# A change to a kernel

A Trainium2 kernel in raw Bass. Each change is traced through the code before it is run; then its result is given, and at the end why.

## The inputs

From the reference program:

~~~python
kernel_name = 'mk_macaron_d2_jaxref_r4_8c5c6d'
~~~

The reference program's inputs, by name, type and shape:

~~~text
L0_attn_x: float32 [8, 512, 256]
L0_attn_wq: float32 [256, 256]
L0_attn_wk: float32 [256, 256]
L0_attn_wv: float32 [256, 256]
L0_attn_in_proj_w: float32 [768, 256]
L0_attn_in_proj_b: float32 [768]
L0_attn_out_w: float32 [256, 256]
L0_attn_out_b: float32 [256]
L0_ffn_Wg: float32 [256, 8]
L0_ffn_W1: float32 [8, 256, 1024]
L0_ffn_b1: float32 [8, 1024]
L0_ffn_W2: float32 [8, 1024, 256]
L0_ffn_b2: float32 [8, 256]
L1_attn_w_q: float32 [16, 256, 64]
L1_attn_w_k: float32 [16, 256, 64]
L1_attn_w_v: float32 [16, 256, 64]
L1_attn_w_o: float32 [1024, 256]
L1_ffn_gate_w: float32 [16, 256]
L1_ffn_w1: float32 [16, 256, 128]
L1_ffn_w2: float32 [16, 128, 256]
L1_ffn_w3: float32 [16, 256, 128]
L1_ffn_ws1: float32 [256, 256]
L1_ffn_ws2: float32 [256, 256]
L1_ffn_ws3: float32 [256, 256]
~~~

## The kernel

This version passes the check below. Parts that the changes do not touch are left out, as marked.

~~~python
import concourse.bass as bass
from concourse import mybir
from contextlib import ExitStack
import numpy as np
F32 = mybir.dt.float32
F32R = mybir.dt.float32r
BF16 = mybir.dt.bfloat16
I32 = mybir.dt.int32
ALU = mybir.AluOpType
ACT = mybir.ActivationFunctionType
AX = mybir.AxisListType
ds = bass.ds
P = 128
TOK, D = 4096, 256
NT = TOK // P
KC = D // P
GT = 4
GTOK = GT * P
# ... lines 19 to 21 left out
E0, CAP, FF = 8, 1024, 1024
FC = FF // P
CC = CAP // P
SEG = P // E0
ROUNDS, WAYS, HOT = 14, 3, 8
ROW = D + E0
# ... lines 28 to 30 left out
        self.eng, self.sem, self.base, self.n = eng, sem, 0, 0
# ... lines 32 to 49 left out
        last = dve.bn_stats(stats[:, t], xs[:, t])
# ... lines 51 to 90 left out
    def sem(self, name):
        return self.nc.alloc_semaphore(name=f"{self.tag}_{name}")
def ffn0_route(nc, tag, x_in, x_out, rows, wg, const, idx):
    with ExitStack() as ctx:
        pool = Pools(nc, ctx, tag)
        sb, ps, sem = pool.sb, pool.ps, pool.sem
# ... lines 97 to 102 left out
        wg_sb = sb("wg", [P, KC, E0])
        logit = sb("logit", [P, E0, NT])
        gate = sb("gate", [P, NT, E0])
# ... lines 106 to 116 left out
        slot_i, col_i, row_i = (sb(n, [P, 2, E0, SEG], I32) for n in ("slot_i", "col_i", "row_i"))
        col_f = sb("col_f", [P, 2, E0, SEG])
        iota8 = sb("iota8", [P, CC])
        iota_b = sb("iota_b", [P, P], BF16)
        row_b = sb("row_b", [P, 2, E0, SEG], BF16)
        hot_c = sb("hot_c", [P, 2 * E0 * SEG, CC])
        ids = sb("ids", [P, 2 * E0 * SEG, 2 * CC], BF16)
# ... lines 124 to 126 left out
        minus_row = sb("minus_row", [P, 2, E0, SEG])
        id_sb = sb("id_sb", [P, E0, 2 * CC])
        tp = ps("tp", [P, 2, 2, 512])
        lg = ps("lg", [P, NT, E0])
        lt = ps("lt", [P, 512])
        sm = ps("sm", [P, 512])
        idp = ps("idp", [P, E0, 2 * CC])
# ... lines 134 to 147 left out
        before = const[:, C_TRI:C_TRI + P]
        CHUNKS = ((0, 2), (2, 5), (5, NG))
        block = ctx.enter_context(nc.Block())
        GROUPS = [(e, h, s0) for e in range(E0) for h in range(2) for s0 in range(0, SEG, HOT)]
# ... lines 152 to 179 left out
        def _(act):
            for g in range(NG):
# ... lines 182 to 184 left out
                for k in range(KC):
                    last = act.activation(xT[:, g % 2, k], tp[:, g % 2, k], ACT.Copy)
# ... lines 187 to 190 left out
            act.activation(gate[:], gate[:], ACT.Copy, scale=0.5).then_inc(gate_ready, 1)
            act.wait_ge(rows_ready, 1)
            for n, (e, h, s0) in enumerate(by_act):
# ... lines 194 to 202 left out
                act.activation(hot_a[:, n % 2], away[:], ACT.Relu, scale=-1.0, bias=const[:, C_POW:C_POW + 1]).then_inc(act_hot, 1)
        @block.tensor
        def _(pe):
# ... lines 206 to 234 left out
            pe.matmul(sm[:, 128:129], const[0:1, C_POW:C_POW + 1].to_broadcast([1, P]),
# ... lines 236 to 247 left out
            def place_ids(group, rows):
                e, h, s0 = group
                for n in range(HOT):
                    col = h * E0 * SEG + e * SEG + s0 + n
# ... lines 252 to 264 left out
        def _(dve):
# ... lines 266 to 313 left out
            st.link(dve.scalar_tensor_tensor(cand[:], ways, units[:, 0:1], lo[:].to_broadcast([P, WAYS]), ALU.mult, ALU.add))
            base = st.n
            with dve.Fori(0, ROUNDS) as i:
# ... lines 317 to 321 left out
                st.link(dve.tensor_scalar(got[:], sm[:, 0:WAYS], CAP - 0.5, None, ALU.is_ge, ALU.add, accum_out=many[:]))
                st.link(dve.scalar_tensor_tensor(lo[:], many[:], units[:, ds(i, 1)], lo[:], ALU.mult, ALU.add))
                st.link(dve.scalar_tensor_tensor(cand[:], ways, units[:, ds(i + 1, 1)], lo[:].to_broadcast([P, WAYS]),
                                                 ALU.mult, ALU.add))
            st.enter(ROUNDS * 3 + base)
            st.link(dve.tensor_scalar(high[:], lo[:], units[:, ROUNDS - 1:ROUNDS], None, ALU.add))
            st.mark(dve.tensor_scalar(over[:], lk[:], high[:], None, ALU.is_ge))
            st.mark(dve.tensor_scalar(ge[:], lk[:], lo[:], None, ALU.is_ge))
            st.wait()
            st.link(dve.tensor_tensor(tie[:], ge[:], over[:], ALU.subtract))
            st.mark(dve.tensor_tensor_scan(pre_over[:], over[:], over[:], 0.0, ALU.add, ALU.bypass))
            st.link(dve.tensor_tensor_scan(pre_tie[:], tie[:], tie[:], 0.0, ALU.add, ALU.bypass))
            dve.tensor_copy(tot2[:, 0:1], pre_over[:, 2 * P - 1:2 * P])
            dve.tensor_copy(tot2[:, 1:2], pre_tie[:, 2 * P - 1:2 * P]).then_inc(dve_for_pe, 1)
            dve.wait_ge(pe_done, 4)
            st.link(dve.tensor_copy(offs[:], sm[:, 0:4]))
            st.link(dve.tensor_tensor(off_tie[:], offs[:, 1:2], offs[:, 2:3], ALU.add))
            st.mark(dve.scalar_tensor_tensor(pre_over[:], pre_over[:], offs[:, 0:1], over[:], ALU.add, ALU.mult))
            st.link(dve.scalar_tensor_tensor(pre_tie[:], pre_tie[:], off_tie[:], tie[:], ALU.add, ALU.mult))
            dve.tensor_tensor(place[:], pre_over[:], pre_tie[:], ALU.add).then_inc(dve_for_pe, 1)
            dve.wait_ge(pe_done, 5)
            flat = lambda a: a[:].rearrange("p h e s -> p (h e s)")
            st.link(dve.tensor_scalar(flat(slot_i), lt[:, 0:2 * P], -1.0, None, ALU.add))
            st.mark(dve.tensor_scalar(flat(col_i), flat(slot_i), 7, None, ALU.arith_shift_right))
            st.link(dve.tensor_scalar(flat(row_i), flat(slot_i), 127, None, ALU.bitwise_and))
            st.mark(dve.tensor_copy(flat(col_f), flat(col_i)))
            dve.tensor_copy(flat(row_b), flat(row_i))
            dve.tensor_scalar(flat(minus_row), flat(row_i), -1.0, None, ALU.mult).then_inc(rows_ready, 1)
            st.mark(dve.tensor_copy(iota8[:], const[:, C_IOTA:C_IOTA + CC]))
            st.link(dve.tensor_copy(iota_b[:], const[:, C_IOTA:C_IOTA + P]))
            n_col = 2 * E0 * SEG
            st.link(dve.tensor_tensor(hot_c[:], flat(col_f).unsqueeze(2).to_broadcast([P, n_col, CC]),
                                      iota8[:].unsqueeze(1).to_broadcast([P, n_col, CC]), ALU.is_equal))
            st.mark(dve.tensor_scalar(ids[:, :, 0:CC], hot_c[:], const[:, C_PART:C_PART + 1], None, ALU.mult))
            for h in range(2):
                tiles = const[:, C_TILE:C_TILE + NT].rearrange("p (s h) -> p h s", h=2)[:, h]
                hv = lambda a: a.rearrange("p (h e s) c -> p h e s c", h=2, e=E0)[:, h]
                for e in range(E0):
                    last = dve.tensor_tensor(hv(ids[:, :, CC:2 * CC])[:, e], hv(hot_c[:])[:, e],
                                      tiles.unsqueeze(2).to_broadcast([P, SEG, CC]), ALU.mult)
            last.then_inc(dve_for_pe, 1)
            for n, group in enumerate(by_dve):
                if n >= 2:
                    dve.wait_ge(hot_used, n - 1)
                e, h, s0 = group
                each = row_b[:, h, e, s0:s0 + HOT].unsqueeze(2).to_broadcast([P, HOT, P])
                dve.tensor_tensor(hot_r[:, n % 2], iota_b[:].unsqueeze(1).to_broadcast([P, HOT, P]), each,
                                  ALU.is_equal).then_inc(hot_ready, 1)
            dve.wait_ge(hot_used, len(by_dve))
            dve.wait_ge(act_used, len(by_act))
            st.link(dve.tensor_copy(id_sb[:], idp[:]))
            dve.scalar_tensor_tensor(idx[:], id_sb[:, :, CC:2 * CC], float(P), id_sb[:, :, 0:CC],
                                     ALU.mult, ALU.add)
def ffn0_experts(nc, tag, rows, x_out, w1, b1, w2, b2, const, idx):
    with ExitStack() as ctx:
        pool = Pools(nc, ctx, tag)
        sb, ps, sem = pool.sb, pool.ps, pool.sem
        HALF = CAP // GTOK
        N = HALF * FC
        LAG, RING = 2, 4
        WCOL = KC * FF + FC * D
        PAIRS = CC // 2
        SPLIT_AT = (2, 3, 4, 5, 7, 9, 11, 13)
        TURN_AT = (8, 10, 12, 14)
        WS = len(SPLIT_AT)
        WP = WCOL // WS
        raw = sb("raw", [P, 2, WCOL])
        w_hi, w_lo = sb("w_hi", [P, 2, WCOL], F32R), sb("w_lo", [P, 2, WCOL], F32R)
        b1_sb = sb("b1", [P, 2, FC])
        b2_sb = sb("b2", [P, E0, D])
        xg = sb("xg", [P, CC, ROW])
        gates = sb("gates", [P, 2, CC])
        x_hi, x_lo = sb("x_hi", [P, 2, KC, CAP], F32R), sb("x_lo", [P, 2, KC, CAP], F32R)
        hid = sb("hid", [P, 2, GTOK])
        h_hi, h_lo = sb("h_hi", [P, RING, GTOK], F32R), sb("h_lo", [P, RING, GTOK], F32R)
        y = sb("y", [P, HALF, GT, D])
        h_ps = ps("h_ps", [P, 2, 512])
        t_ps = ps("t_ps", [P, 2, 512])
        o_ps = ps("o_ps", [P, HALF, GT, D])
        b1_in = [sem("b1_in0"), sem("b1_in1")]
# ... lines 402 to 407 stand in the diff
        w2_done, y_sum, y_ready, added = sem("w2_done"), sem("y_sum"), sem("y_ready"), [sem("added0"), sem("added1")]
        w1v = w1.rearrange("e (k p) f -> e p k f", p=P)
        w2v = w2.rearrange("e (f p) d -> e p f d", p=P)
        ident = const[:, C_ID:C_ID + P]
        block = ctx.enter_context(nc.Block())
        def w1_of(part, b, k, f):
            return part[:, b, k * FF + f * P:k * FF + (f + 1) * P]
        def w2_of(part, b, f):
            return part[:, b, KC * FF + f * D:KC * FF + (f + 1) * D]
        def loads_of(e, b):
            return 16 * (e // 2 + 1) if isinstance(e, int) else e * 8 + (8 if b else 16)
        def later(e):
            return not isinstance(e, int) or e > 0
        def over_experts(eng, body):
            body(0, 0, True)
            with eng.Fori(0, E0 // 2 - 1) as i:
                body(i * 2 + 1, 1, True)
                body(i * 2 + 2, 0, True)
            body(E0 - 1, 1, False)
        @block.sync
        def _(sp):
            def weights(e, b):
                sp.dma_start(raw[:, b, 0:KC * FF].rearrange("p (k f) -> p k f", k=KC), w1v[e]).then_inc(w_in[b], 16)
                sp.dma_start(raw[:, b, KC * FF:WCOL].rearrange("p (f d) -> p f d", f=FC), w2v[e]).then_inc(w_in[b], 16)
            def bias(e, b):
                sp.dma_start(b1_sb[:, b], b1[e]).then_inc(b1_in[b], 16)
            weights(0, 0)
            bias(0, 0)
            sp.dma_start(b2_sb[:], b2.rearrange("(o e) d -> o e d", o=1).to_broadcast([P, E0, D])).then_inc(b2_in, 16)
            weights(1, 1)
            bias(1, 1)
            for e in range(2, E0):
                sp.wait_ge(w_lo_done, (e - 1) * WS)
                weights(e, e % 2)
                if e > 2:
                    sp.wait_ge(hid_ready, (e - 2) * N)
                    bias(e - 1, (e - 1) % 2)
            sp.wait_ge(hid_ready, (E0 - 2) * N)
            bias(E0 - 1, (E0 - 1) % 2)
        @block.gpsimd
        def _(gp):
            def gather(e):
                for c in range(CC):
                    gp.indirect_dma_start(out=xg[:, c], out_offset=None, in_=rows,
                                          in_offset=bass.IndirectOffsetOnAxis(ap=idx[:, e, c:c + 1], axis=0)).then_inc(gathered[c // 2], 16)
            def gather_next(e):
                gp.wait_ge(t_ready, e * PAIRS)
# ... lines 455 to 466 stand in the diff
            gather_next(1)
            for e in range(E0):
                scatter(e, 0)
                if e + 2 < E0:
                    gather_next(e + 2)
                scatter(e, 1)
            for g in range(HALF):
                gp.wait_ge(added[g], E0 * 16 * GT)
        @block.tensor
        def _(pe):
            def transposes(e, j):
                pe.wait_ge(gathered[j], e * 32 + 32)
                if j >= 2 or later(e):
                    pe.wait_ge(x_lo_done, e * PAIRS + (j - 1))
                for c in range(2):
                    for k in range(KC):
                        last = pe.transpose(t_ps[:, j % 2, (k * 2 + c) * P:(k * 2 + c + 1) * P],
                                            xg[:, 2 * j + c, k * P:(k + 1) * P], ident)
                last.then_inc(t_ready, 1)
            def up(e, b, n):
                g, f = divmod(n, FC)
                if f == 0:
                    pe.wait_ge(x_lo_done, e * PAIRS + PAIRS // HALF * (g + 1))
                if n == 0:
                    pe.wait_ge(w_lo_done, e * WS + WS)
                if n >= 2 or later(e):
                    pe.wait_ge(hid_ready, e * N + (n - 1))
                for k in range(KC):
                    cols = slice(g * GTOK, (g + 1) * GTOK)
                    last = mm3(pe, h_ps[:, n % 2], w1_of(w_hi, b, k, f), w1_of(w_lo, b, k, f),
                               x_hi[:, b, k, cols], x_lo[:, b, k, cols], k == 0, k == KC - 1)
# ... lines 498 to 503 stand in the diff
                for t in range(GT):
# ... lines 505 to 511 stand in the diff
                    if n >= LAG:
                        down(e, b, n - LAG)
                    elif later(e):
                        down(e - 1, 1 - b, N + n - LAG)
                    if isinstance(e, int) and e == 0 and n in (0, 2):
                        transposes(0, 2 + n // 2)
                    if more and n in TURN_AT:
                        transposes(e + 1, TURN_AT.index(n))
            for j in range(PAIRS // HALF):
                transposes(0, j)
            over_experts(pe, body)
            for n in range(N - LAG, N):
                down(E0 - 1, 1, n)
        @block.scalar
        def _(act):
            def split_w(e, b, m):
                if m == 0:
                    act.wait_ge(w_in[b], 2 * loads_of(e, b))
                    if not isinstance(e, int) or e > 1:
                        act.wait_ge(w2_done, (e - 1) * N)
                cols = slice(m * WP, (m + 1) * WP)
                act.activation(w_hi[:, b, cols], raw[:, b, cols], ACT.Copy).then_inc(w_hi_done, 1)
            def split_x(e, b, j):
                act.wait_ge(t_ready, e * PAIRS + (j + 1))
                act.activation(x_hi[:, b, :, j * 2 * P:(j + 1) * 2 * P], t_ps[:, j % 2].rearrange("p (k c) -> p k c", k=KC),
                               ACT.Copy).then_inc(x_hi_done, 1)
            def scale_y(e, b, g):
                act.wait_ge(y_sum, e * HALF + (g + 1))
                for t in range(GT):
                    last = act.activation(y[:, g, t], y[:, g, t], ACT.Copy, scale=gates[:, b, g * GT + t:g * GT + t + 1])
                last.then_inc(y_ready, 1)
            def body(e, b, more):
                act.wait_ge(b1_in[b], loads_of(e, b))
                for n in range(N):
                    act.wait_ge(h_ready, e * N + (n + 1))
                    if n >= 2 or later(e):
                        act.wait_ge(hid_lo, e * N + (n - 1))
                    f = n % FC
                    act.activation(hid[:, n % 2], h_ps[:, n % 2], ACT.Gelu, bias=b1_sb[:, b, f:f + 1]).then_inc(hid_ready, 1)
                    act.wait_ge(hid_ready, e * N + (n + 1))
                    if n >= RING or later(e):
                        act.wait_ge(w2_done, e * N + (n + 1 - RING))
                    act.activation(h_hi[:, n % RING], hid[:, n % 2], ACT.Copy).then_inc(hid_hi, 1)
                    if more and n in SPLIT_AT:
                        split_w(e + 1, 1 - b, SPLIT_AT.index(n))
                    if isinstance(e, int) and e == 0 and n in (0, 2):
                        split_x(0, 0, 2 + n // 2)
                    if more and n in TURN_AT:
                        split_x(e + 1, 1 - b, TURN_AT.index(n))
                    if n == LAG and later(e):
                        scale_y(e - 1, 1 - b, 1)
                    if n == FC + LAG:
                        scale_y(e, b, 0)
            for m in range(WS):
                split_w(0, 0, m)
# ... lines 567 to 573 stand in the diff
                dve.wait_ge(w_hi_done, e * WS + (m + 1))
                cols = slice(m * WP, (m + 1) * WP)
                dve.tensor_tensor(w_lo[:, b, cols], raw[:, b, cols], w_hi[:, b, cols].bitcast(F32), ALU.subtract).then_inc(w_lo_done, 1)
            def split_x(e, b, j):
                dve.wait_ge(x_hi_done, e * PAIRS + (j + 1))
                cols = slice(j * 2 * P, (j + 1) * 2 * P)
                dve.tensor_tensor(x_lo[:, b, :, cols], t_ps[:, j % 2].rearrange("p (k c) -> p k c", k=KC),
                                  x_hi[:, b, :, cols].bitcast(F32), ALU.subtract).then_inc(x_lo_done, 1)
            def take_gates(e, b):
                for j in range(PAIRS):
                    dve.wait_ge(gathered[j], e * 32 + 32)
                if not isinstance(e, int) or e > 1:
                    dve.wait_ge(y_ready, (e - 1) * HALF)
                gate = xg[:, :, D + e] if isinstance(e, int) else xg[:, :, ds(e + D, 1)].rearrange("p c o -> p (c o)")
                dve.tensor_copy(gates[:, b], gate).then_inc(gates_done, 1)
            def b2_of(e):
                return b2_sb[:, e].unsqueeze(1) if isinstance(e, int) else b2_sb[:, ds(e, 1)]
            def add_b2(e, b, g):
                dve.wait_ge(w2_done, e * N + (g + 1) * FC)
                if later(e):
                    dve.wait_ge(added[g], e * (16 * GT))
                dve.tensor_tensor(y[:, g], o_ps[:, g], b2_of(e).to_broadcast([P, GT, D]), ALU.add).then_inc(y_sum, 1)
            def body(e, b, more):
                for n in range(N):
                    dve.wait_ge(hid_hi, e * N + (n + 1))
                    dve.tensor_tensor(h_lo[:, n % RING], hid[:, n % 2], h_hi[:, n % RING].bitcast(F32), ALU.subtract).then_inc(hid_lo, 1)
                    if more and n in SPLIT_AT:
                        split_w(e + 1, 1 - b, SPLIT_AT.index(n))
                    if isinstance(e, int) and e == 0 and n in (0, 2):
                        split_x(0, 0, 2 + n // 2)
                    if isinstance(e, int) and e == 0 and n == 3:
                        take_gates(0, 0)
                    if more and n in TURN_AT:
                        split_x(e + 1, 1 - b, TURN_AT.index(n))
                    if n == LAG and later(e):
                        add_b2(e - 1, 1 - b, 1)
                    if n == FC + LAG:
                        add_b2(e, b, 0)
                    if more and n == FC + 1:
                        take_gates(e + 1, 1 - b)
            for m in range(WS):
                split_w(0, 0, m)
            for j in range(PAIRS // HALF):
# ... lines 617 to 623 stand in the diff
HCOL = 2 * INTER
UCOL = KC * HCOL + D
COLS, BODY = 144, 8
TWO, TURN = 2, BODY // 2
TILE_STEPS = COLS // TWO
AHEAD = BODY
RAW, TAKE, BY_POOL = 4, 8, 12
CHUNKS = ((0, 2), (2, 5), (5, NG))
LOGIT = 2 * E1
CODE = 134 * P
def moe(nc, tag, x_in, x_out, xn_rows, o_rows, picks, here, gate_w, w1, w3, w2, const):
    with ExitStack() as ctx:
        pool = Pools(nc, ctx, tag, 512)
        sb, ps, sem = pool.sb, pool.ps, pool.sem
        big = sb("big", [P, 16 * NT * E1])
        w_hi, w_lo = sb("w_hi", [P, E1 * UCOL], F32R), sb("w_lo", [P, E1 * UCOL], F32R)
        raw, zw_hi, zw_lo = sb("raw", [P, RAW, UCOL]), sb("zw_hi", [P, SHARED * UCOL], F32R), sb("zw_lo", [P, SHARED * UCOL], F32R)
        xh, xl = sb("xh", [P, 2 * KC * GTOK], F32R), sb("xl", [P, 2 * KC * GTOK], F32R)
        xg = sb("xg", [P, BODY, D])
        s1, hid = sb("s1", [P, GTOK]), sb("hid", [P, GTOK])
        hh, hl = sb("hh", [P, SHARED * GTOK], F32R), sb("hl", [P, SHARED * GTOK], F32R)
        stats = sb("stats", [P, NT, 6])
        mean, var, rstd, shift, tmp = (sb(n, [P, NT]) for n in ("mean", "var", "rstd", "shift", "tmp"))
        half = sb("half", [P, NT], I32)
        gw, gw_hl = sb("gw", [P, KC, E1]), sb("gw_hl", [P, KC, P], F32R)
        best = sb("best", [P, NT, 8])
        r1, r2 = sb("r1", [P, NT]), sb("r2", [P, NT])
        g1, g2 = sb("g1", [P, NT, EG]), sb("g2", [P, NT, EG])
        less, ones, chosen = (sb(n, shape, BF16) for n, shape in (("less", [P, P]), ("ones", [P, P]), ("chosen", [P, NT * E1])))
        count_i, tiles_i = sb("count_i", [P, E1], I32), sb("tiles_i", [P, E1], I32)
        tiles, ends, starts, diagonal, own_end = (
            sb(n, [P, w]) for n, w in (("tiles", E1), ("ends", E1), ("starts", E1), ("diagonal", E1), ("own_end", 1)))
        iota_b = sb("iota_b", [P, COLS], BF16)
        tile_no = sb("tile_no", [P, AHEAD + COLS + BODY])
        passed = sb("passed", [P, AHEAD + COLS + BODY], BF16)
        ids, ids_i = sb("ids", [P, NT]), sb("ids_i", [P, NT], I32)
        place_i, row_i, col_i, back = (sb(n, [P, NT, TOPK], I32) for n in ("place_i", "row_i", "col_i", "back"))
        row, minus_row, col, coef = (sb(n, [P, NT, TOPK]) for n in ("row", "minus_row", "col", "coef"))
        slots, token_i = sb("slots", [P, COLS]), sb("token_i", [P, COLS], I32)
        owner = sb("owner", [P, AHEAD + COLS + BODY])
        N_WORDS = (AHEAD + COLS + BODY) // 8
        part_f, part_i = sb("part_f", [P, 2 * N_WORDS]), sb("part_i", [P, 2 * N_WORDS], I32)
        words = sb("words", [P, N_WORDS], I32)
        pa, ph, pt, po = (ps(n, [P, 2, 512]) for n in ("pa", "ph", "pt", "po"))
        loaded = [sem(f"loaded{g}") for g in range(NG)]
        c_loaded, own, norm_ready, xn_dve, xn_act, xn_stored = (
            sem(n) for n in ("c_loaded", "own", "norm_ready", "xn_dve", "xn_act", "xn_stored"))
        a_ready, a_hi_done, a_lo_done = sem("a_ready"), sem("a_hi_done"), sem("a_lo_done")
        gw_ready, lg_ready, lg_out, lg_back, soft_in, soft_out = (
            sem(n) for n in ("gw_ready", "lg_ready", "lg_out", "lg_back", "soft_in", "soft_out"))
        chosen_ready, ranked, passed_ready, owned, hot_ready, hot_used, ids_ready, token_ready, words_ready = (
            sem(n) for n in ("chosen_ready", "ranked", "passed_ready", "owned", "hot_ready", "hot_used", "ids_ready", "token_ready",
                             "words_ready"))
        w_in, w_hi_done, w_lo_pool, w_lo_dve = [sem(f"w_in{b}") for b in range(RAW)], sem("w_hi_done"), sem("w_lo_pool"), sem("w_lo_dve")
        gathered = [sem(f"gathered{s}") for s in range(TURN)]
        t_ready, x_hi_done, x_lo_done, h_ready, s1_ready, hid_ready = (
            sem(n) for n in ("t_ready", "x_hi_done", "x_lo_done", "h_ready", "s1_ready", "hid_ready"))
        ht_ready, h_hi_done, h_lo_done, o_ready, y_act, y_dve = (
            sem(n) for n in ("ht_ready", "h_hi_done", "h_lo_done", "o_ready", "y_act", "y_dve"))
        rows_ready, away_ready, hot_act = sem("rows_ready"), sem("away_ready"), sem("hot_act")
        factored, picks_out = sem("factored"), sem("picks_out")
        stored = [sem("stored0"), sem("stored1")]
        xs_in = [sem(f"xs_in{b}") for b in range(4)]
        xn_in = [sem("xn_in0"), sem("xn_in1")]
        z_ready, zx_hi, zx_lo, zh_ready, zs_ready, zhid_ready, zh_hi, zh_lo, zo_ready, po_free = (
            sem(f"z{n}") for n in ("t", "x_hi", "x_lo", "h", "s", "hid", "h_hi", "h_lo", "o", "po"))
        taken = [sem(f"taken{s}") for s in range(TAKE)]
        used, out_stored = sem("used"), [sem(f"out_stored{b}") for b in range(4)]
        xv = x_in.rearrange("(t p) d -> p t d", p=P)
        ov = x_out.rearrange("(t p) d -> p t d", p=P)
        nv = xn_rows.rearrange("(t p) d -> p t d", p=P)
        rv = o_rows.rearrange("(p c) d -> p c d", p=P)
        ident = const[:, C_ID:C_ID + P]
        xs = big[:].rearrange("p (t d) -> p t d", d=D)
        table = lambda n: big[:, n * NT * E1:(n + 1) * NT * E1].rearrange("p (t e) -> p t e", e=E1)
        lg, q2, pre, total, before, keep_t, keep = (table(n) for n in (0, 1, 2, 4, 5, 6, 7))
        sc, q, order, each = (table(n) for n in (8, 9, 10, 11))
        y = big[:, 0:BODY * D].rearrange("p (s d) -> p s d", d=D)
        takes = w_hi[:, 0:TAKE * TOPK * D].bitcast(F32).rearrange("p (s k d) -> p s k d", s=TAKE, d=D)
        xr = [part.rearrange("p (t d) -> p t d", d=D) for at in (12, 14, 0, 2) for part in (big[:, at * NT * E1:(at + 2) * NT * E1],)]
# ... lines 704 to 971 left out
        def _(act):
            def copy(out, in_, ready):
                act.activation(out, in_, ACT.Copy).then_inc(ready, 1)
# ... lines 975 to 979 left out
            def norm(g):
# ... lines 981 to 983 left out
                for t in range(g * GT + 2, g * GT + GT):
                    last = act.activation(xs[:, t], xs[:, t], ACT.Identity, scale=rstd[:, t:t + 1], bias=shift[:, t:t + 1])
# ... lines 986 to 991 left out
            def step(j, u, _):
# ... lines 993 to 1009 left out
                if within(j, 4) and u % 2 == 0:
# ... lines 1011 to 1014 left out
                    act.activation(y[:, TWO * s:TWO * s + TWO], po[:, s % 2].rearrange("p (m d) -> p m d", d=D),
                                   ACT.Copy).then_inc(y_act, 2)
# ... lines 1017 to 1035 left out
            def hot_rows():
                act.wait_ge(rows_ready, 1)
                for n in range(NT // 2):
# ... lines 1039 to 1047 left out
                    act.activation(hot_row[:, t % 3], away[:].rearrange("p (k c) -> p k c", k=TOPK), ACT.Relu, scale=-1.0,
# ... lines 1049 to 1086 left out
        def _(dve):
            st = Steps(dve, own)
            wide = lambda a: a[:].unsqueeze(2).to_broadcast([P, NT, E1])
# ... lines 1090 to 1121 left out
            def choose():
# ... lines 1123 to 1138 left out
                mine = g1[:].unsqueeze(3).to_broadcast([P, NT, EG, EG])
                other = g1[:].unsqueeze(2).to_broadcast([P, NT, EG, EG])
# ... lines 1141 to 1148 left out
                st.link(dve.tensor_tensor(by_group(q), by_group(sc), g1[:].unsqueeze(3).to_broadcast([P, NT, EG, E1 // EG]), ALU.mult))
# ... lines 1150 to 1152 left out
                fourth = best[:, :, TOPK - 1:TOPK].to_broadcast([P, NT, E1])
# ... lines 1154 to 1161 left out
            def places():
# ... lines 1163 to 1173 left out
                st.link(dve.scalar_tensor_tensor(by_expert(before), starts[:].unsqueeze(2).to_broadcast([P, E1, NT]), float(P),
# ... lines 1175 to 1188 left out
            def lists():
                for t in range(NT):
                    if t >= 3:
                        dve.wait_ge(hot_used, t - 2)
                    if t % 2 == 0:
                        dve.tensor_tensor(hot_row[:, t % 3], iota_b[:, 0:P].unsqueeze(1).to_broadcast([P, TOPK, P]),
                                          row[:, t].unsqueeze(2).to_broadcast([P, TOPK, P]), ALU.is_equal)
# ... lines 1196 to 1203 left out
            def owners():
# ... lines 1205 to 1208 left out
                st.link(dve.tensor_tensor(of_four, of_four, sixteenths.unsqueeze(1).to_broadcast([P, 2 * N_WORDS, 4]), ALU.mult))
# ... lines 1210 to 1343 left out
def attention0(nc, tag, x_in, x_out, wq, wk, wv, wqi, wki, wvi, b_in, b_row, wo, rope, mask, const):
    SCALE = DK0 ** -0.5
    with ExitStack() as ctx:
        pool = Pools(nc, ctx, tag)
        sb, ps, sem = pool.sb, pool.ps, pool.sem
        WC = KC * D
# ... lines 1350 to 1456 left out
        def _(sp):
# ... lines 1458 to 1468 left out
            sp.dma_start(rows_b[:], b_row.rearrange("(o n) d -> o n d", o=1).to_broadcast([P, 2, D])).then_inc(b_vec_in, 16)
# ... lines 1470 to 1650 left out
        def _(act):
            def copy(out, in_, done, **more):
                act.activation(out, in_, ACT.Copy, **more).then_inc(done, 1)
# ... lines 1654 to 1729 left out
            copy(w_hi[:, 3], raw[:, 3], wh_done, scale=SCALE)
# ... lines 1731 to 1745 left out
        def _(gp):
# ... lines 1747 to 1759 left out
            def batch(b, buf, first, last_one):
# ... lines 1761 to 1765 left out
                gp.tensor_tensor(x_res[:], x_res[:], rows_b[:, 1].unsqueeze(1).to_broadcast([P, GT, D]), ALU.add).then_inc(xb_ready, 1)
# ... lines 1767 to 1773 left out
        def _(dve):
# ... lines 1775 to 1829 left out
            def maxima_out(quad, par, b, before):
# ... lines 1831 to 1834 left out
                each = nm[:, par].unsqueeze(2).to_broadcast([P, QT, 2, 4])
                st.link(dve.tensor_copy(out[:, :, :, 0:4], each))
                dve.tensor_tensor(out[:, :, :, 4:8], each, out[:, :, :, 0:4].bitcast(F32), ALU.subtract).then_inc(nm_ready, 1)
            def do(job, b, buf):
# ... lines 1839 to 1855 left out
                elif kind == "v2":
# ... lines 1857 to 1859 left out
                    row = rows_b[:, 0].rearrange("p (o h i) -> p o h i", o=1, i=DK0).to_broadcast([P, 2, H0, DK0])
# ... lines 1861 to 1863 left out
                elif kind == "zt":
# ... lines 1865 to 1871 left out
                    dve.tensor_tensor(z[:, :, c:c + 4 * DK0].rearrange("p t (g i) -> p t g i", g=4), each[:, :, :, 0:DK0],
                                      inv[:, m % 2].unsqueeze(3).to_broadcast([P, QT, 4, DK0]), ALU.mult).then_inc(m_done[bank(job, b)], 1)
# ... lines 1874 to 1961 left out
def attention1(nc, tag, x_in, x_out, o_rows, picks, wq, wk, wv, wo, const):
    SCALE = DK1 ** -0.5
    with ExitStack() as ctx:
        pool = Pools(nc, ctx, tag, 256)
        sb, ps, sem = pool.sb, pool.ps, pool.sem
        WC = H1 * DK1
        HALF = WC // 2
# ... lines 1969 to 1977 left out
        v = sb("v", [P, 2, QT, HALF])
# ... lines 1979 to 1989 left out
        picks_in, added, taken = sem("picks_in"), sem("added"), [[sem(f"taken{b}{n}") for n in range(2)] for b in range(2)]
# ... lines 1991 to 2056 left out
        def _(pe):
# ... lines 2058 to 2076 left out
            def project_v(hf, t, place, b):
                take(place, b)
                for k in range(KC):
                    c = k * WC + hf * HALF
                    last = mm3(pe, m_ps, x_hi[:, k, t * P:(t + 1) * P], x_lo[:, k, t * P:(t + 1) * P],
                               w_hi[2][:, c:c + HALF], w_lo[2][:, c:c + HALF], k == 0, k == KC - 1)
# ... lines 2083 to 2192 left out
        def _(act):
            def copy(out, in_, done, scale=1.0):
                act.activation(out, in_, ACT.Copy, scale=scale).then_inc(done, 1)
# ... lines 2196 to 2280 left out
        def _(gp):
            one = const[:, C_POW:C_POW + 1].unsqueeze(2).unsqueeze(3).to_broadcast([P, QT, 2, DK1])
            def widen(pair, buf):
                gp.wait_ge(inv_ready, pair + 1)
                each = inv[:, buf].rearrange("p (h t) -> p t h", h=2).unsqueeze(3).to_broadcast([P, QT, 2, DK1])
                gp.tensor_tensor(wide[:, buf], each, one, ALU.mult).then_inc(wide_ready, 1)
            def fetch(k, b, first):
# ... lines 2288 to 2291 left out
                for t in range(GT):
                    if k >= 2 and t % 2 == 0:
                        gp.wait_ge(added, b * 2 * TOPK + ((k - 2) * 2 + t // 2 + 1))
# ... lines 2295 to 2319 left out
        def _(dve):
# ... lines 2321 to 2330 left out
            def add_rows(k, half_n, b):
# ... lines 2332 to 2334 left out
                if k:
                    dve.wait_ge(added, b * 2 * TOPK + ((k - 1) * 2 + half_n + 1))
# ... lines 2337 to 2340 left out
                last.then_inc(added, 1)
# ... lines 2342 to 2367 left out
            def next_norm(pr, s, b):
# ... lines 2369 to 2371 left out
                if (pr, s) == (4, 2):
                    dve.wait_ge(added, b * 2 * TOPK + 2 * TOPK)
# ... lines 2374 to 2479 left out
def program(nc, x, wg, w1, b1, w2, b2, wq, wk, wv, wqi, wki, wvi, b_in, b_row, wo, rope, mask,
# ... lines 2481 to 2486 left out
    with ExitStack() as ctx:
# ... lines 2488 to 2494 left out
        def ffn0(tag, x_in, x_out):
            with ExitStack() as held:
                idx = held.enter_context(nc.sbuf_tensor(f"{tag}_idx", [P, E0, CC], I32))
# ... lines 2498 to 2535 left out
def kernel(L0_attn_x, L0_attn_wq, L0_attn_wk, L0_attn_wv, L0_attn_in_proj_w, L0_attn_in_proj_b, L0_attn_out_w,
# ... lines 2537 to 2545 left out
    both = lambda w, s: np.concatenate([a(w), a(s).reshape(D, 2, P).transpose(1, 0, 2)])
    arrays = {
# ... lines 2548 to 2550 left out
        "b1": a(L0_ffn_b1).reshape(E0, FC, P).transpose(0, 2, 1),
# ... lines 2552 to 2576 left out
    taken = {name: nc.dram_tensor(f"{name}_dram", array.shape, F32, kind="ExternalInput").ap() for name, array in arrays.items()}
# ... lines 2578 to 2581 left out
~~~

## The check

Each version is built for the chip and then run in the instruction-level simulator with its race detector on. The run must end, and the outputs must be finite and agree with the reference within bounds. A version can fail by a data race, a semaphore race, a deadlock, NaN or inf, wrong values, a read of memory that it has not written, or a refusal by the build. The simulator fills memory that was never written with NaN and refuses most reads of bytes that still belong to an earlier tile.

## Change 1, to the kernel above

~~~diff
--- before.py
+++ after.py
@@ -402,6 +402,7 @@
         w_in = [sem("w_in0"), sem("w_in1")]
         w_hi_done, w_lo_done = sem("w_hi_done"), sem("w_lo_done")
         b2_in = sem("b2_in")
+        end_done, end_sum, end_ready = sem("end_done"), sem("end_sum"), sem("end_ready")
         gathered, gates_done = [sem(f"gathered{j}") for j in range(PAIRS)], sem("gates_done")
         t_ready, x_hi_done, x_lo_done = sem("t_ready"), sem("x_hi_done"), sem("x_lo_done")
         h_ready, hid_ready, hid_hi, hid_lo = sem("h_ready"), sem("hid_ready"), sem("hid_hi"), sem("hid_lo")
@@ -455,12 +456,16 @@
                 gp.wait_ge(gates_done, e)
                 gather(e)
             def scatter(e, g):
-                gp.wait_ge(y_ready, e * HALF + g + 1)
+                in_end = (e, g) == (E0 - 1, HALF - 1)
+                if not in_end:
+                    gp.wait_ge(y_ready, e * HALF + g + 1)
                 if g == 0 and e > 0:
                     for half_ in range(HALF):
                         gp.wait_ge(added[half_], e * 16 * GT)
                 for t in range(GT):
                     c = g * GT + t
+                    if in_end:
+                        gp.wait_ge(end_ready, t + 1)
                     gp.indirect_dma_start(out=x_out, out_offset=bass.IndirectOffsetOnAxis(ap=idx[:, e, c:c + 1], axis=0),
                                           in_=y[:, g, t], in_offset=None, compute_op=ALU.add).then_inc(added[g], 16)
             gather(0)
@@ -498,6 +503,7 @@
                 last.then_inc(h_ready, 1)
             def down(e, b, n):
                 g, f = divmod(n, FC)
+                in_end = isinstance(e, int) and e == E0 - 1 and n == N - 1
                 pe.wait_ge(hid_lo, e * N + (n + 1))
                 if f == 0 and later(e):
                     pe.wait_ge(y_sum, (e - 1) * HALF + (g + 1))
@@ -505,7 +511,9 @@
                     cols = slice(t * P, (t + 1) * P)
                     last = mm3(pe, o_ps[:, g, t], h_hi[:, n % RING, cols], h_lo[:, n % RING, cols],
                                w2_of(w_hi, b, f), w2_of(w_lo, b, f), f == 0 and t % 2 == 0, f == FC - 1)
-                last.then_inc(w2_done, 1)
+                    if in_end and t < GT - 1:
+                        last.then_inc(end_done, 1)
+                last.then_inc(end_done if in_end else w2_done, 1)
             def body(e, b, more):
                 for n in range(N):
                     up(e, b, n)
@@ -567,7 +575,9 @@
             for j in range(PAIRS // HALF):
                 split_x(0, 0, j)
             over_experts(act, body)
-            scale_y(E0 - 1, 1, 1)
+            for t in range(GT):
+                act.wait_ge(end_sum, t + 1)
+                act.activation(y[:, 1, t], y[:, 1, t], ACT.Copy, scale=gates[:, 1, GT + t:GT + t + 1]).then_inc(end_ready, 1)
         @block.vector
         def _(dve):
             def split_w(e, b, m):
@@ -617,7 +627,10 @@
                 split_x(0, 0, j)
             dve.wait_ge(b2_in, 16)
             over_experts(dve, body)
-            add_b2(E0 - 1, 1, 1)
+            dve.wait_ge(added[1], (E0 - 1) * (16 * GT))
+            for t in range(GT):
+                dve.wait_ge(end_done, t + 1)
+                dve.tensor_tensor(y[:, 1, t], o_ps[:, 1, t], b2_sb[:, E0 - 1], ALU.add).then_inc(end_sum, 1)
 E1, TOPK, EG, TOPG = 16, 4, 4, 2
 SHARED = 2
 INTER = 128
~~~

### Trace

1. The diff, hunk by hunk.
- Hunk 1 allocates three semaphores: `end_done`, `end_sum`, `end_ready`.
- Hunk 2, `scatter` on GpSimd: for (e, g) = (7, 1) the wait on `y_ready` is replaced by `end_ready >= t + 1` before each of the four scatters of `y[:, 1, t]`.
- Hunk 3, `down` on TensorE: `in_end` is true for e = 7, n = N - 1.
- Hunk 4, `down`: in that call the last matmul of each t increments `end_done`, and `w2_done` is not incremented.
- Hunk 5, ScalarE tail: `scale_y(7, 1, 1)` becomes four activations, each waiting on `end_sum >= t + 1` and incrementing `end_ready`.
- Hunk 6, VectorE tail: `add_b2(7, 1, 1)` becomes a wait on `added[1]` and four adds from `o_ps[:, 1, t]` into `y[:, 1, t]`, each waiting on `end_done >= t + 1` and incrementing `end_sum`.

2. Constants. GT = 4, GTOK = 512, CAP = 1024, so HALF = 2. FC = 8, N = 16, LAG = 2, D = 256, E0 = 8. The call with `in_end` is `down(7, 1, 15)` from `for n in range(N - LAG, N): down(E0 - 1, 1, n)`, with g = 1, f = 7. Inside the `Fori`, e is not an int and `in_end` is false. In `body(7, 1, False)` the calls are `down(6, ...)` for n = 14, 15 and `down(7, 1, 0..13)`, all false. So `in_end` holds once.

3. Does any wait still need the `w2_done` increment that is gone? The total was 8 × 16 = 128 and is now 127.
- `split_w` on ScalarE waits `(e - 1) * N`, at most 6 × 16 = 96.
- The ScalarE body waits `e * N + (n + 1 - RING)`, at most 112 + 12 = 124.
- `add_b2` waits `e * N + (g + 1) * FC`. The remaining calls peak at `add_b2(7, 1, 0)`: 112 + 8 = 120. The only wait for 128 was the removed `add_b2(7, 1, 1)`.
All remaining waits are reachable at 127.

4. `y_sum` and `y_ready` each lose their last increment, 16 down to 15.
- `pe.wait_ge(y_sum, (e - 1) * HALF + (g + 1))` peaks at e = 7, g = 1: 12 + 2 = 14.
- `scale_y` peaks at (7, 0): 14 + 1 = 15.
- `take_gates` waits `y_ready >= (e - 1) * HALF`, at most 12. `scatter(7, 0)` waits 15.
The wait for 16 in `scatter(7, 1)` is skipped by `if not in_end`. No deadlock arises from these counts.

5. The new counts. `end_done` gets t = 0, 1, 2 from `if in_end and t < GT - 1` and t = 3 from the line after the loop, four in all, each from TensorE and attached to a matmul; no matmul carries two increments. `end_sum` gets four from VectorE, `end_ready` four from ScalarE. Each semaphore has one incrementing engine and waits at 1, 2, 3, 4, so each wait value names one instruction. The chain TensorE → VectorE → ScalarE → GpSimd has no backward edge.

6. The layout of `o_ps`. Its shape is `[P, HALF, GT, D]` in fp32. One `o_ps[:, g, t]` is 256 × 4 = 1024 bytes per partition, half of a 2 KiB bank. The whole tensor is 2 × 4 × 1024 = 8192 bytes, four banks. `h_ps` and `t_ps` are 2 × 512 × 4 = 4096 bytes each, two banks each, so the three tensors fill all 8 banks and `o_ps` must start on a bank boundary. Relative to its start:
- (1, 0): bytes 4096–5119, bank 2
- (1, 1): bytes 5120–6143, bank 2
- (1, 2): bytes 6144–7167, bank 3
- (1, 3): bytes 7168–8191, bank 3
The start flag `f == 0 and t % 2 == 0` agrees: one clearing matmul per bank, with t and t + 1 as a pair. All accesses span the 128 partitions, so all four quadrants.

7. Is the VectorE read of `o_ps[:, 1, t]` kept apart from TensorE writes into the same bank? Running the tail by hand:
- TensorE finishes the matmuls of t = 0 into bank 2, `end_done` = 1. It goes straight on to t = 1, also bank 2. The printed loop has no wait between `cols = ...`, `mm3` and the increment; the only waits of `down` (`hid_lo`, `y_sum`) stand before the loop.
- VectorE passes `dve.wait_ge(end_done, 1)` and reads bytes 4096–5119 of bank 2, while the matmuls of t = 1 write bytes 5120–6143 of bank 2. Nothing orders the two: TensorE does not wait on `end_sum`, and VectorE's wait covers only t = 0.
- Does `dve.wait_ge(added[1], 448)` hold VectorE back? It counts the scatters of experts 0–6, issued by GpSimd, and says nothing about the matmuls of `down(7, 1, 15)`.
- t = 1: the wait is `end_done >= 2`, bank 2 is finished, TensorE is in bank 3. Clean.
- t = 2: the wait is `end_done >= 3`, the read is in bank 3 while t = 3 may be writing bank 3. The same conflict.
- t = 3: the wait is 4, all matmuls are done. Clean.
The Trainium skill, PSUM — Partial Sum Buffer, states that a TensorE write and a VectorE read in one bank and quadrant collide even at disjoint columns, and that the guard has to be by bank and quadrant, not by address. The removed `dve.wait_ge(w2_done, 128)` was that guard: it held the read until all four t were written. The new code guards by address, so the reads at t = 0 and t = 2 are unordered against writes to their bank. This is a PSUM bank conflict.

8. Accumulation bits. With f = 7 no matmul of the last call has the start flag, and the VectorE reads do not alter the bits. The sums are complete per t when `end_done` reaches t + 1.

9. Operands. `b2_sb[:, E0 - 1]` is [P, 256], as are `y[:, 1, t]` and `o_ps[:, 1, t]`; one input is in PSUM, which is legal. `b2_sb` is covered by `dve.wait_ge(b2_in, 16)`. The scale `gates[:, 1, GT + t:GT + t + 1]` equals the old `g * GT + t` at g = 1, b = 1. It was written by `take_gates(7, 1)`, and ScalarE already used that buffer in `scale_y(7, 1, 0)`.

10. The buffer `y[:, 1]`. The write over expert 6's rows waits `added[1] >= 7 × 64 = 448`, the full count of those scatters; later increments of `added[1]` come only behind `end_ready`, after this wait. Per t, the VectorE write, the ScalarE update and the scatter are chained by `end_sum` and `end_ready`, on disjoint SBUF columns. The accumulating scatters of (7, 1) still come after the `added[half_]` waits for expert 6 in `scatter(7, 0)`, and the closing wait for 8 × 64 = 512 is still met.

11. Weighing. Counts, shapes and SBUF ordering close. The one fault is step 7: missing order between VectorE reads and TensorE writes in two banks of `o_ps`, present in the semaphore graph whatever the schedule. The forecast is a data race in the form of a PSUM bank conflict, first met at `o_ps[:, 1, 0]` read against the matmuls into `o_ps[:, 1, 1]`.

Verdict before the run: it fails with a data race (chance of passing: 7 in 100).

### Result

The version failed with a data race.

~~~text
PsumBankConflict: PSUM bank conflict (core 0): DVE READ(ae_o_ps) and the earlier PE WRITE(ae_o_ps) both use PSUM bank 6, partitions 0-31, and nothing orders them: the earlier instruction is PE instruction #2832 and engine DVE is only synchronized with PE instructions through #2829.
Prior Instruction I-3097 :  PE Matmult out=[dt.float32@ae_o_ps_set+1280:[[2048, 128], [1, 256]]] in=[dt.float32r@ae_w_hi_set+7936:[[8192, 128], [1, 256]], dt.float32r@ae_h_lo_set+1664:[[2048, 128], [1, 128]]] start_tensor_calc=False stop_tensor_calc=True tile_size=(128, 128) tile_position=(0, 0)  update:S[ae_end_done]++1
Current Instruction I-4208 : DVE TensorTensor wait:S[ae_end_done]>=1 out=[dt.float32@ae_y_set+1024:[[2048, 128], [1, 256]]] in=[dt.float32@ae_o_ps_set+1024:[[2048, 128], [1, 256]], dt.float32@ae_b2_set+1792:[[2048, 128], [1, 256]]] op=AluOpType.add  update:S[ae_end_sum]++1
~~~

## Trying a fix

Step 7 found this: VectorE's read of `ae_o_ps` at +1024 (t = 0), after `end_done >= 1`, meets PE #2832 writing +1280 (t = 1), same bank 6; the wait reaches only #2829. The wait must count both t of a bank; t = 2 likewise.

~~~diff
--- before.py
+++ after.py
@@ -630,5 +630,5 @@
             dve.wait_ge(added[1], (E0 - 1) * (16 * GT))
             for t in range(GT):
-                dve.wait_ge(end_done, t + 1)
+                dve.wait_ge(end_done, t // 2 * 2 + 2)
                 dve.tensor_tensor(y[:, 1, t], o_ps[:, 1, t], b2_sb[:, E0 - 1], ALU.add).then_inc(end_sum, 1)
 E1, TOPK, EG, TOPG = 16, 4, 4, 2
~~~

The waits become 2, 2, 4, 4, so each read of `o_ps` follows both writes into its bank; while bank 2 is read, TensorE writes only bank 3. Four increments reach 4 without waiting on VectorE, so no deadlock arises, and the uncounted ones follow the counted ones in TensorE's order. The tail's `end_sum` and `end_ready` chain is unchanged. The remaining risk is a second fault hidden behind the first; the counts and buffers in the trace argue against one. Chance of passing: 94 in 100.

The patched version passed the check.

The run confirms that waiting for both halves of a bank clears the conflict and leaves the counts reachable; the patched version was not run on a chip. The patch cures the fault. It gives up the overlap of the adds at t = 0 and t = 2 with their bank partners' matmuls. The forecast's "without waiting on VectorE" is false: `down` first waits on `hid_lo`, which VectorE increments; those counts come before VectorE's tail waits, so no deadlock follows.

## Why change 1 failed

The rule is in the Trainium skill, PSUM — Partial Sum Buffer: two engines must be ordered per bank and quadrant, even at disjoint columns. In the passing kernel `add_b2(E0 - 1, 1, 1)` kept it by waiting for `w2_done` after all four t.

A chip would be harmed where the two accesses overlap in time: by that page, overlapping accesses raise `PSUM_COLLISION` (status 1004) and the reader mostly gets wrong data (not run).

The trace in hindsight. Step 7 decided it, on the layout of step 6: its relative bank 2 plus the four banks of `h_ps` and `t_ps` agrees with the bank in the message.

The result bears out the bank alignment that step 6 inferred from the eight-bank total. The second conflict of step 7, t = 2 against t = 3, was never reported, as the failing run names the first conflict alone; the patched version lacks it, since it waits for `end_done >= 4` before that read. The body of `mm3` is left out; step 7 took it to hold no wait, and the message bears that out as far as it goes: I-3097 carries no wait, and nothing orders it against the read.

To carry over. When one wait before a PSUM read is split into per-slice waits so that VectorE or ScalarE starts while TensorE still writes, work out each slice's 2 KiB bank and 32-partition quadrants, and check that every matmul writing there is ordered against the read, not only the matmuls of the slice read.
